# A change to a kernel

A Trainium2 kernel in raw Bass. Each change is traced through the code before it is run; then its result is given, and at the end why.

## The inputs

From the reference program:

~~~python
kernel_name = 'mk_xattn_ffn_d1_seqx_r4_1a51a3'
~~~

The reference program's inputs, by name, type and shape:

~~~text
x: float32 [4, 512, 512]
ctx_2048: float32 [4, 512, 512]
L0_xattn_Wh: float32 [4, 128, 128]
L0_xattn_wg_w: float32 [512, 512]
L0_xattn_wo_w: float32 [512, 512]
L0_xattn_gn_gamma: float32 [512]
L0_xattn_gn_beta: float32 [512]
L0_ffn_Wg: float32 [16, 512]
L0_ffn_W1: float32 [16, 352, 512]
L0_ffn_W3: float32 [16, 352, 512]
L0_ffn_W2: float32 [16, 512, 352]
L0_ffn_Ws1: float32 [704, 512]
L0_ffn_Ws3: float32 [704, 512]
L0_ffn_Ws2: float32 [512, 704]
~~~

## The kernel

This version passes the check below. Parts that the changes do not touch are left out, as marked.

~~~python
from contextlib import ExitStack
import concourse.bass as bass
from concourse import mybir
ALU = mybir.AluOpType
ACT = mybir.ActivationFunctionType
F32 = mybir.dt.float32
F32R = mybir.dt.float32r
BF16 = mybir.dt.bfloat16
I32 = mybir.dt.int32
U32 = mybir.dt.uint32
AX = mybir.AxisListType.X
P = 128
B, S, D = 4, 512, 512
H, HD = 4, 128
KT = D // P
# ... lines 16 to 19 left out
NT = TOK // P
# ... lines 21 to 25 left out
XR = 4
# ... lines 27 to 30 left out
W13 = KT * 2 * INTER
WCOL = W13 + IC * D
# ... lines 33 to 50 left out
def pipeline(eng, tiles, parts, ramp=2, ring=2, each_pass=None):
    most = max(a for a, _ in parts)
    least = min(a for a, _ in parts)
    lo = min(max(0, ramp - least), tiles)
    hi = max(lo, tiles - max(0, most))
    hi -= (hi - lo) % ring
    def peeled(s):
        for ahead, fn in parts:
            t = s + ahead
            if 0 <= t < tiles:
                fn(t, t % ring, t // ring)
    for s in range(-max(0, most), lo):
        peeled(s)
    if hi > lo:
        with eng.Fori(0, (hi - lo) // ring) as j:
            if each_pass:
                each_pass(j)
            for u in range(ring):
                for ahead, fn in parts:
                    t = lo + u + ahead
                    fn(ring * j + t, t % ring, j + t // ring)
    for s in range(hi, tiles - min(0, least)):
        peeled(s)
# ... lines 74 to 105 left out
def xattn_moe(nc, x, heads, wg, wo, gn, wr, wexp, tables, qdecay, out):
    outer = ExitStack()
    with outer:
        def psum(name, shape, dt):
            return outer.enter_context(nc.psum_tensor(name, shape, dt))
        def sem(name):
            return outer.enter_context(nc.semaphore(name))
        def keep(name, shape, dt):
            return outer.enter_context(nc.sbuf_tensor(name, shape, dt))
        const = keep("const", [P, C_ALL], F32)
        cbf = keep("cbf", [P, 2, P], BF16)
        res = keep("res", [P, NT * D], F32)
        xnT = res[:, :].rearrange("p (h n) -> p h n", h=H)
        x1 = res[:, :].rearrange("p (t n) -> p t n", t=NT)
        with ExitStack() as parts:
            q_hi = parts.enter_context(nc.sbuf_tensor("q_hi", [P, B, S], F32R))
            q_lo = parts.enter_context(nc.sbuf_tensor("q_lo", [P, B, S], F32R))
            parts.enter_context(nc.sbuf_tensor("raw_keep", [P, WCOL - 2 * B * S + KT * D], F32))
# ... lines 124 to 128 left out
        with ExitStack() as front:
            wg_hi = front.enter_context(nc.sbuf_tensor("wg_hi", [P, KT, D], F32R))
            wg_lo = front.enter_context(nc.sbuf_tensor("wg_lo", [P, KT, D], F32R))
        with ExitStack() as early:
            def sb1(name, shape, dt):
                return early.enter_context(nc.sbuf_tensor(name, shape, dt))
# ... lines 135 to 143 left out
            gate_out = sb1("gate_out", [P, 2, D], F32)
            w_sum, v_sum = gate_out[:, 0, :], gate_out[:, 1, :]
            wg_sb = sb1("wg_sb", [P, KT, D], F32)
            xq = sb1("xq", [P, XR, D], F32)
        with ExitStack() as routing:
            routing.enter_context(nc.sbuf_tensor("whi_first", [P, WCOL], F32))
            def sb4(name, shape, dt):
                return routing.enter_context(nc.sbuf_tensor(name, shape, dt))
# ... lines 152 to 161 left out
        with ExitStack() as late:
            late.enter_context(nc.sbuf_tensor("heads_keep", [P, KT * D + B * S + 2 * HCOL + AT_COL + HD + H * S + B + 2 * D], F32))
            wo_hi = late.enter_context(nc.sbuf_tensor("wo_hi", [P, KT, D], F32R))
            wo_lo = late.enter_context(nc.sbuf_tensor("wo_lo", [P, KT, D], F32R))
# ... lines 166 to 168 left out
        with ExitStack() as front:
            xn_hi = front.enter_context(nc.sbuf_tensor("xn_hi", [P, 2, KT, P], F32R))
            xn_lo = front.enter_context(nc.sbuf_tensor("xn_lo", [P, 2, KT, P], F32R))
        with ExitStack() as mid:
            def sb2(name, shape, dt):
                return mid.enter_context(nc.sbuf_tensor(name, shape, dt))
            o_sb = sb2("o_sb", [P, NT, D], F32)
            xin = sb2("xin", [P, 2, D], F32)
            gin = sb2("gin", [P, 2, D], F32)
            gn_sb = sb2("gn_sb", [P, 2, D], F32)
            wr_sb = sb2("wr_sb", [P, KT, E], F32)
            zero = sb2("zero", [P, D], F32)
            st1 = sb2("st1", [P, 2, 6], F32)
            mv1 = sb2("mv1", [P, 2, 2], F32)
            sd1 = sb2("sd1", [P, 2, 2], F32)
# ... lines 184 to 190 left out
            xr = sb2("xr", [P, XR, D], F32)
            xT = sb2("xT", [P, 2, KT, P], F32R)
            xT_lo = sb2("xT_lo", [P, 2, KT, P], F32R)
            xT2 = sb2("xT2", [P, 2, KT, P], F32)
        def sb3(name, shape, dt):
            return keep(name, shape, dt)
        xg = sb3("xg", [P, XG, D], F32)
        xhi = sb3("xhi", [P, 2, KT * P], F32R)
        xlo = sb3("xlo", [P, 2, KT * P], F32R)
# ... lines 200 to 212 left out
        packf = sb3("packf", [1, NR // XG], F32)
        packed = sb3("packed", [1, NR // XG], I32)
        ecmp = sb3("ecmp", [1, NR, E], F32)
        ysb = sb3("ysb", [P, 2, D], F32)
        scat = sb3("scat", [P, XR, D], F32)
        hhi.append(sb3("hhi_odd", [P, IC * P], F32R))
        hlo.append(sb3("hlo_odd", [P, IC * P], F32R))
        hrow = sb3("hrow", [P, 2, IC * P], F32)
        hblk = sb3("hblk", [P, XG, IC * P], F32)
        wo_sb = raw[:, 1, 0:KT * D].rearrange("p (k n) -> p k n", k=KT)
        gate_gamma, gate_beta = head_in[:, 0, 2 * S:3 * S], head_in[:, 0, 3 * S:4 * S]
        gath = raw[:, :, :].rearrange("p a n -> p (a n)")[:, 0:GR * TOPK * D].rearrange("p (r k n) -> p r k n", r=GR, k=TOPK)
        ps = psum("ps", [P, 8, 512], F32)
        gate_d = nc.dram_tensor("gate_d", [TOK, D], F32, kind="Internal").ap()
        xn_d = nc.dram_tensor("xn_d", [TOK, D], F32, kind="Internal").ap()
        xslot_d = nc.dram_tensor("xslot_d", [NR * P, D], F32, kind="Internal").ap()
        yslot_d = nc.dram_tensor("yslot_d", [NR * P, D], F32, kind="Internal").ap()
        h_d = nc.dram_tensor("h_d", [XG * P, IC * P], F32, kind="Internal").ap()
        qdec_loaded = sem("qdec_loaded")
        c_loaded, t_loaded, w3_loaded = sem("c_loaded"), sem("t_loaded"), sem("w3_loaded")
        w1_loaded = [sem(f"w1_loaded{c}") for c in range(KT)]
        x_loaded = [sem(f"x_loaded{r}") for r in range(XR)]
# ... lines 235 to 240 stand in the diff
        s1_gate = sem("s1_gate")
        gate_stored = [sem(f"gate_stored{p}") for p in range(2)]
        head_loaded = [sem(f"head_loaded{p}") for p in range(2)]
        g_mm, g_ready, v_mm, v_ready, q_mm, q_ready = (sem(n) for n in ("g_mm", "g_ready", "v_mm", "v_ready", "q_mm", "q_ready"))
        s_mm, s_abs, at_max, at_ready, o_mm, o_ready = (sem(n) for n in ("s_mm", "s_abs", "at_max", "at_ready", "o_mm", "o_ready"))
        v_rest, q_high, q_rest, c_high, c_rest, at_high, at_rest = (
            sem(n) for n in ("v_rest", "q_high", "q_rest", "c_high", "c_rest", "at_high", "at_rest"))
        sum_c, sum_w, sum_mm, sum_ready = (sem(n) for n in ("sum_c", "sum_w", "sum_mm", "sum_ready"))
        o_inv = sem("o_inv")
        o_stats, o_aggr, o_std, o_rstd = (sem(n) for n in ("o_stats", "o_aggr", "o_std", "o_rstd"))
        gate_loaded = [sem(f"gate_loaded{p}") for p in range(2)]
        x3_loaded = [sem(f"x3_loaded{p}") for p in range(2)]
        o_normed, o_gamma, o_beta, gated = (sem(n) for n in ("o_normed", "o_gamma", "o_beta", "gated"))
        gate_affine, o_gated = sem("gate_affine"), sem("o_gated")
        a_tr, a_xT, a_lo, a_mm = (sem(n) for n in ("a_tr", "a_xT", "a_lo", "a_mm"))
        wo_high, wo_low = sem("wo_high"), sem("wo_low")
        x1_ready, l_stats, l_aggr, l_std, l_rstd, xn_ready = (sem(n) for n in ("x1_ready", "l_stats", "l_aggr", "l_std", "l_rstd", "xn_ready"))
        b_tr, b_xT, r_mm, r_ready = (sem(n) for n in ("b_tr", "b_xT", "r_mm", "r_ready"))
        xn_stored = [sem(f"xn_stored{r}") for r in range(XR)]
        rt, rt_low, rt_exp, rt_sel, rt_mm, rt_slots, rt_done = (sem(n) for n in ("rt", "rt_low", "rt_exp", "rt_sel", "rt_mm", "rt_slots", "rt_done"))
        raw_loaded = [sem(f"raw_loaded{p}") for p in range(2)]
# ... lines 262 to 293 left out
        def _(sp):
            sp.dma_start(xq[:, 0, :], rows(x, 0)).then_inc(x_loaded[0], 16)
            sp.dma_start(const[:, 0:C_REST], tables[:, 0:C_REST]).then_inc(c_loaded, 16)
            sp.dma_start(xq[:, 1, :], rows(x, 1)).then_inc(x_loaded[1], 16)
            for c in range(KT):
                sp.dma_start(wg_sb[:, c, :], wg[c * P:(c + 1) * P, :]).then_inc(w1_loaded[c], 16)
            def load_x(t, r, turn):
                if type(t) is int and t < 2:
                    return
                sp.wait_ge(s1_tr, t + 1)
                sp.dma_start(xq[:, r, :], rows(x, t)).then_inc(x_loaded[r], 16)
# ... lines 305 to 310 left out
            pipeline(sp, NT, [(3, load_x), (-2, store_gate)], ring=XR)
            sp.dma_start(wo_sb, wo.rearrange("(k p) n -> p k n", p=P)).then_inc(w3_loaded, 16)
            sp.dma_start(gn_sb[:, :, :], gn[None, :, :].to_broadcast([P, 2, D])).then_inc(w3_loaded, 16)
# ... lines 314 to 320 left out
            for c in range(NR // 8):
                sp.dma_start(xslot_d[c * 8 * P:(c + 1) * 8 * P, :].rearrange("(p r) n -> p r n", p=P),
                             zero[:, None, :].to_broadcast([P, 8, D])).then_inc(zeroed, 16)
            for c in range(NT * TOPK // 8, NR // 8):
                sp.dma_start(yslot_d[c * 8 * P:(c + 1) * 8 * P, :].rearrange("(p r) n -> p r n", p=P),
                             zero[:, None, :].to_broadcast([P, 8, D])).then_inc(y_zeroed, 16)
# ... lines 327 to 352 left out
            pipeline(sp, NT, [(3, load_gate), (-2, store_xn), (1, load_x3), (0, first_tiles)], ramp=NT, ring=B)
# ... lines 354 to 371 left out
            pipeline(sp, NT, [(XG, next_tile), (3, load_scat)], ring=XG)
            sp.wait_ge(zeroed, 16 * (NR // 8))
            sp.wait_ge(rt_done, 1)
            def load_slots(t, r, turn):
# ... lines 376 to 379 left out
                elif type(t) is int and t == NL:
                    for i in range(XR):
                        sp.wait_ge(scattered[i], 16 * TOPK * (NT // XR))
                load_tile(NT, xslot_d)(t, r, turn)
            def load_h(t, r, turn):
                if type(t) is int and t == NR - 1:
                    return
                hold(sp, h_stored[r], 16 * (turn + 1))
                if type(t) is not int or t >= XG:
                    hold(sp, h_tr, NT + t - XG + 1)
                sp.dma_start(hblk[:, r, :], h_d[r * P:(r + 1) * P, :]).then_inc(h_loaded[r], 16)
            sp.wait_ge(y_zeroed, 16 * (NR - NT * TOPK) // 8)
            stream(sp, [(NR, True, [(-1, load_h), (XG + 1, load_slots), (-3, store_y)], None),
                        (NT, False, [(0, None), (XG + 1, load_tile(NT + NR, xn_d)), (-4, store_out)], None)], XG)
            for p in range(2):
                sp.wait_ge(out_stored[p], 16 * (NT // 2))
        @block.gpsimd
        def _(pool):
            def load_weights(p, o):
                pool.dma_start(raw[:, p, :].rearrange("p (c n) -> p c n", c=PIECES), wexp[o, :, :, :].rearrange("c p n -> p c n")).then_inc(raw_loaded[p], 16)
            def load_head(h):
                pool.wait_ge(s_mm, ST * (h - 1))
                pool.dma_start(head_in[:, h % 2, :], heads[h, :, :]).then_inc(head_loaded[h % 2], 16)
            def load_quarter(h, q):
# ... lines 404 to 409 stand in the diff
                for q in range(4):
                    pool.wait_ge(s1_tr, XR + 2 + 4 * h + q)
                    load_quarter(h, q)
            pool.dma_start(qdec[:, :, :], qdecay[None, :, :].to_broadcast([P, H, S])).then_inc(qdec_loaded, 16)
            def diagonal(h, j):
                pool.wait_ge(at_max, ST * h + j + 1)
                blk = at_sb[:, AT_OFF[j]:AT_OFF[j] + P]
                pool.affine_select(out=blk, in_=blk, compare_op=ALU.is_ge, fill=0.0, base=0,
                                   pattern=[[1, P]], channel_multiplier=-1).then_inc(at_ready, 1)
            def at_remainder(h, j):
                blk = slice(AT_OFF[j], AT_OFF[j] + S - P * j)
                pool.wait_ge(at_high, ST * h + j + 1)
                pool.tensor_tensor(at_lo[:, blk], at_sb[:, blk], at_hi[:, blk].bitcast(F32), ALU.subtract).then_inc(at_rest, 1)
            def ctx_remainder(h):
                for b in range(B):
                    cols = slice(b * S, (b + 1) * S)
                    pool.wait_ge(c_high, B * h + b + 1)
                    pool.tensor_tensor(ctx_lo[:, cols], head_in[:, h % 2, cols], ctx_hi[:, cols].bitcast(F32), ALU.subtract).then_inc(c_rest, 1)
            def q_remainder(h):
                for b in range(B):
                    pool.wait_ge(q_high, B * h + b + 1)
                    pool.tensor_tensor(q_lo[:, b, :], q_sb[:, b, :], q_hi[:, b, :].bitcast(F32), ALU.subtract).then_inc(q_rest, 1)
            def first_gates():
# ... lines 433 to 435 left out
                pool.tensor_tensor(gate_gamma, gin[:, 0, :], gn_sb[:, 0, :], ALU.mult).then_inc(gate_affine, 1)
                pool.tensor_tensor(gate_beta, gin[:, 0, :], gn_sb[:, 1, :], ALU.mult).then_inc(gate_affine, 1)
                pool.sem_inc(o_gamma, 1)
                pool.sem_inc(o_beta, 1)
            def wo_remainder(h):
                pool.wait_ge(wo_high, h + 1)
                pool.tensor_tensor(wo_lo[:, h, :], wo_sb[:, h, :], wo_hi[:, h, :].bitcast(F32), ALU.subtract).then_inc(wo_low, 1)
# ... lines 443 to 460 left out
            def split(o, p, half, before):
                up, down = slice(0, W13), slice(W13, WCOL)
# ... lines 463 to 468 left out
                pool.tensor_tensor(wlo[:, p, up], raw[:, p, up], whi[:, p, up].bitcast(F32), ALU.subtract).then_inc(w13_ready, 1)
# ... lines 470 to 472 left out
                pool.tensor_tensor(wlo[:, p, down], raw[:, p, down], whi[:, p, down].bitcast(F32), ALU.subtract).then_inc(w2_ready, 1)
# ... lines 474 to 477 left out
            def affine(t, p, half):
                hold(pool, o_normed, t + 1)
                pool.tensor_tensor(o_sb[:, bass.ds(t, 1), :], o_sb[:, bass.ds(t, 1), :], gn_sb[:, 0:1, :], ALU.mult).then_inc(o_gamma, 1)
                hold(pool, o_gamma, t + 1)
                pool.tensor_tensor(o_sb[:, bass.ds(t, 1), :], o_sb[:, bass.ds(t, 1), :], gn_sb[:, 1:2, :], ALU.add).then_inc(o_beta, 1)
            def first_low(t):
                pool.wait_ge(first_hi, t + 1)
                at = slice(t * PIECE, (t + 1) * PIECE)
                pool.tensor_tensor(wlo[:, 0, at], raw[:, 0, at], whi[:, 0, at].bitcast(F32), ALU.subtract).then_inc(first_lo, 1)
# ... lines 487 to 489 left out
            for t in range(1, NT):
                if t == B:
                    pool.wait_ge(wo_low, KT)
# ... lines 493 to 533 left out
            pipeline(pool, NW - 4, [(0, set_on)])
# ... lines 535 to 539 left out
            for t in range(NT):
                if 1 <= t < GR:
                    pool.wait_ge(gathered[t - 1], 16 * TOPK)
                if t >= GR:
                    pool.wait_ge(mm1, 2 + NT + NR + t - 2)
                    pool.wait_ge(comb, TOPK * (t - GR + 1))
                for k in range(TOPK):
                    pool.indirect_dma_start(
                        out=gath[:, t % GR, k, :], out_offset=None, in_=yslot_d,
                        in_offset=bass.IndirectOffsetOnAxis(ap=sloti[:, t * TOPK + k:t * TOPK + k + 1], axis=0)).then_inc(gathered[t % GR], 16)
        @block.scalar
        def _(act):
            act.sem_inc(s1_gate, 2)
            act.sem_inc(y_out, 2)
            act.wait_ge(zero_ready, 1)
            act.activation(sd3[:, 0, 0:1], zero[:, 0:1], ACT.Sqrt).then_inc(warm, 1)
            act.wait_ge(c_loaded, 16)
            def wg_split(ks):
                for k in ks:
                    act.wait_ge(w1_loaded[k], 16)
                    act.activation(wg_hi[:, k, :], wg_sb[:, k, :], ACT.Copy).then_inc(wg_high, 1)
            def std_1(t, p, half):
# ... lines 562 to 571 stand in the diff
                act.activation(xn_hi[:, p, :, :], ps[:, p, :], ACT.Copy).then_inc(s1_xT, 1)
            def keep_1(t, p, half):
                act.wait_ge(s1_xlo, t + 1)
                act.activation(xnT[:, :, bass.ds(t * P, P)], ps[:, p, :].rearrange("p (k n) -> p k n", k=KT), ACT.Copy).then_inc(s1_xnT, 1)
            def relu_1(t, p, half):
                act.wait_ge(s1_mm, 2 + t + 1)
                if type(t) is not int or t >= 2:
                    act.wait_ge(gate_stored[p], 16 * half)
                act.activation(gate_out[:, p, :], ps[:, 2 + p, :], ACT.Relu).then_inc(s1_gate, 1)
            def evac_1_on(t, p, half):
                if type(t) is not int or t:
                    evac_1(t, p, half)
            def ctx_high(h, batches=range(B)):
                act.wait_ge(head_loaded[h % 2], 64 + 16 * (h // 2))
                act.wait_ge(s_mm, ST * h)
                for b in batches:
                    cols = slice(b * S, (b + 1) * S)
                    act.activation(ctx_hi[:, cols], head_in[:, h % 2, cols], ACT.Copy).then_inc(c_high, 1)
# ... lines 590 to 596 stand in the diff
                    act.activation(q_hi[:, b, :], q_sb[:, b, :], ACT.Copy).then_inc(q_high, 1)
            def at_rounded(h, j):
                blk = slice(AT_OFF[j], AT_OFF[j] + S - P * j)
                act.wait_ge(at_ready, ST * h + j + 1)
                act.activation(at_hi[:, blk], at_sb[:, blk], ACT.Copy).then_inc(at_high, 1)
            def values_high(h, blocks):
                for tt in blocks:
                    act.wait_ge(v_mm, ST * h + tt + 1)
                    act.activation(v_hi[:, tt, :], ps[:, V_BANK[tt], :], ACT.Copy).then_inc(v_ready, 1)
            def head(h, p, half):
                act.wait_ge(o_mm, ST * h)
                values_high(h, (0, 1) if h + 1 == H else range(ST))
                act.wait_ge(w3_loaded, 48)
                act.activation(wo_hi[:, h, :], wo_sb[:, h, :], ACT.Copy).then_inc(wo_high, 1)
                for j in range(ST):
                    act.wait_ge(s_mm, ST * h + j + 1)
                    n = S - P * j
                    act.activation(at_sb[:, AT_OFF[j]:AT_OFF[j] + n], ps[:, 4 + j % 2, 0:n], ACT.Abs,
                                   scale=const[:, bass.ds(C_KDEC + h * ST + j, 1)]).then_inc(s_abs, 1)
                    if j == 1:
                        act.wait_ge(sum_mm, h + 1)
                        act.wait_ge(o_ready, ST * h)
                        act.activation(v_sum, ps[:, 6, :], ACT.Copy).then_inc(sum_ready, 1)
# ... lines 620 to 659 left out
            def first_high(slot):
                def fn(t, p, half):
                    if slot and type(t) is int and t == 0:
                        act.wait_ge(raw_loaded[1], 16)
                    act.activation(whi[:, slot, bass.ds(t * PIECE, PIECE)], raw[:, slot, bass.ds(t * PIECE, PIECE)], ACT.Copy).then_inc(first_hi, 1)
                return fn
            def evac_a(t, p, half):
# ... lines 667 to 669 left out
                act.activation(xT[:, p, :, :], ps[:, p, :], ACT.Copy).then_inc(a_xT, 1)
# ... lines 671 to 680 left out
            def evac_b(t, p, half):
# ... lines 682 to 684 left out
                act.activation(xT2[:, p, :, :], ps[:, 4 + p, :], ACT.Copy).then_inc(b_xT, 1)
            def std_3(t, p, half):
                act.wait_ge(l_aggr, t + 1)
                act.activation(sd1[:, p, 0:1], mv1[:, p, 1:2], ACT.Sqrt, bias=const[:, C_EPS:C_EPS + 1]).then_inc(l_std, 1)
# ... lines 689 to 698 left out
            def x_high(base):
                def fn(t, p, half):
                    act.wait_ge(x_tr, XG + base + t + 1)
                    act.wait_ge(mm1, base + t + 1)
                    act.activation(xhi[:, p, :], ps[:, p, :], ACT.Copy).then_inc(x_hi, 1)
                return fn
            def keep_tile(t, p):
                act.wait_ge(r_mm, t + 1)
                act.activation(logits[:, bass.ds(t, 1), :], ps[:, 6 + p:7 + p, 0:E], ACT.Copy).then_inc(r_ready, 1)
# ... lines 708 to 716 left out
            pipeline(act, NT, [(1, evac_on), (4, norm_ahead), (0, std_late), (0, std_3), (-2, evac_b_on), (0, first_high(0)), (-3, keep_logits), (0, early)])
# ... lines 718 to 726 left out
            def h_high(base):
                def fn(t, p, half):
# ... lines 729 to 733 left out
                    act.activation(hhi[p][:, :], ps[:, 4, 0:IC * P], ACT.Copy).then_inc(h_hi, 1)
# ... lines 735 to 738 left out
            def y_evac(t, p, half):
# ... lines 740 to 746 left out
                act.activation(ysb[:, p, :], ps[:, 5 + p, :], ACT.Copy).then_inc(y_out, 1)
# ... lines 748 to 770 left out
            def store_h(t, r, turn):
                if type(t) is int and t == NR - 1:
                    return
                hold(act, h_ready, NT + t + 1)
                if type(t) is not int or t >= XG:
                    hold(act, h_loaded[r], 16 * turn)
                act.dma_start(h_d[r * P:(r + 1) * P, :].rearrange("a b -> (a b)").rearrange("(q t n) -> t q n", q=NQ, t=P),
                              hrow[:, r % 2, :].rearrange("t (q n) -> t q n", q=NQ)).then_inc(h_stored[r], 16)
            def by_two(fn):
                return lambda t, r, turn: fn(t, r % 2, 2 * turn + r // 2)
            def high_first(t, r, turn):
                if type(t) is int and t < XG:
                    by_two(h_high(NT))(t, r, turn)
            def high_later(t, r, turn):
                if type(t) is not int or t >= XG:
                    by_two(h_high(NT))(t, r, turn)
            pipeline(act, NT, [(1, x_high_on), (0, silu_on), (0, h_high(0)), (0, second_high), (0, exponents), (0, expert_high)], ramp=12)
            stream(act, [(NR, True, [(0, by_two(silu_g(NT))), (0, store_h), (-2, high_first), (2, by_two(x_high_e)), (-2, high_later), (-3, by_two(y_evac))], None),
                         (NT, True, [(0, by_two(silu_g(NT + NR))), (0, None), (-1, by_two(h_high(NT + NR))), (2, by_two(x_high(NT + NR))), (0, None), (0, None)], None)], XG)
        @block.tensor
        def _(pe):
            pe.sem_inc(s1_tr, XR)
# ... lines 793 to 800 stand in the diff
                    mm = pe.transpose(dst[:, k * P:(k + 1) * P], src[:, k * P:(k + 1) * P], ident)
                mm.then_inc(done, 1)
            def tr_1(t, r, turn):
                p = r % 2
                pe.wait_ge(s1_xn, t + 1)
                if type(t) is not int or t >= 2:
# ... lines 807 to 827 stand in the diff
                mm.then_inc(s1_mm, 1)
            def gram(h):
                wT = head_in[:, h % 2, HC_WT:HC_WT + HD]
                pe.wait_ge(head_loaded[h % 2], 64 + 16 * (h // 2))
                pe.wait_ge(v_rest, ST * h)
                pe.matmul(ps[:, g_bank(h), 0:HD], wT, wT, start=True, stop=True).then_inc(g_mm, 1)
            def first_gram(t, r, turn):
                if type(t) is int and t == NT - 2:
                    gram(0)
            pipeline(pe, NT, [(1, tr_1_on), (0, first_gram), (0, gate_1)], ring=XR)
            def queries(h):
                pe.wait_ge(g_ready, h + 1)
                for b in range(B):
                    if h == 0:
                        pe.wait_ge(s1_xnT, ST * (b + 1))
                    else:
                        pe.wait_ge(q_ready, B * h + max(b - 1, 0))
                    pe.matmul(ps[:, q_bank(h, b), :], g_sb[:, :], xnT[:, h:h + 1, b * S:(b + 1) * S],
                              start=True, stop=True).then_inc(q_mm, 1)
            def values(h):
                pe.wait_ge(v_rest, ST * h)
                if h == 0:
                    pe.wait_ge(s1_gate, 2 + NT)
                    pe.wait_ge(s1_xnT, NT)
# ... lines 852 to 865 left out
            def scores(h):
                ctxT = head_in[:, h % 2, 0:TOK]
                for j in range(ST):
                    pe.wait_ge(s_abs, ST * h + max(j - 1, 0))
                    dst = ps[:, 4 + j % 2, 0:S - P * j]
                    for b in range(B):
                        blk, mine = slice(b * S + j * P, b * S + (j + 1) * P), slice(P * j, S)
# ... lines 873 to 886 left out
            def products(h, before_last=None):
                pe.wait_ge(sum_ready, h + 1)
                for i in range(ST):
# ... lines 890 to 894 left out
                    for j in range(i + 1):
                        blk = slice(AT_OFF[j] + (i - j) * P, AT_OFF[j] + (i - j + 1) * P)
# ... lines 897 to 900 left out
            def tr_a(t, r, turn):
# ... lines 902 to 907 left out
                transposes(ps[:, p, :], o_sb[:, t, :], KT, a_tr)
            def first_tr_a():
# ... lines 910 to 912 left out
                transposes(ps[:, 0, :], o_sb[:, 0, :], KT, a_tr)
# ... lines 914 to 927 left out
            def proj(t, r, turn):
# ... lines 929 to 932 left out
                elif t == 0:
                    pe.wait_ge(wo_low, KT)
                for k in range(KT):
                    pe.matmul(ps[:, 2 + p, :], xT[:, p, k, :], wo_hi[:, k, :], start=(k == 0), stop=False)
                    pe.matmul(ps[:, 2 + p, :], xT[:, p, k, :], wo_lo[:, k, :], start=False, stop=False)
                    mm = pe.matmul(ps[:, 2 + p, :], xT_lo[:, p, k, :], wo_hi[:, k, :], start=False, stop=(k == KT - 1))
                mm.then_inc(a_mm, 1)
            def tr_b(t, r, turn):
# ... lines 941 to 944 left out
                transposes(ps[:, 4 + p, :], xr[:, r, :], KT, b_tr)
            def router(t, r, turn):
# ... lines 947 to 950 left out
                elif t == 0:
                    pe.wait_ge(o_ready, ST * H)
                for k in range(KT):
                    mm = pe.matmul(ps[:, 6 + p, 0:E], xT2[:, p, k, :], wr_sb[:, k, :], start=(k == 0), stop=(k == KT - 1))
                mm.then_inc(r_mm, 1)
            def up(base, which, halves=(0, 1)):
                def fn(t, r, turn):
# ... lines 958 to 962 left out
                    elif 1 in halves:
# ... lines 964 to 971 left out
                    for m in halves:
# ... lines 973 to 977 left out
                        for k in range(KT):
# ... lines 979 to 983 left out
                            mm = pe.matmul(ps[:, bank, 0:INTER], xl, wh, start=False, stop=(k == KT - 1))
# ... lines 985 to 995 left out
            pipeline(pe, NT, [(1, tr_a), (0, proj), (-2, tr_b_on), (-3, router_on)], ramp=NT, ring=XR)
# ... lines 997 to 1011 left out
            def down(base, which):
                def fn(t, r, turn):
# ... lines 1014 to 1022 left out
                    for k in range(IC):
                        c = W13 + k * D
                        hh, hl = hhi[p][:, k * P:(k + 1) * P], hlo[p][:, k * P:(k + 1) * P]
                        wh, wl = whi[:, a, c:c + D], wlo[:, a, c:c + D]
# ... lines 1027 to 1050 left out
            def up_on(t, r, turn):
# ... lines 1052 to 1054 left out
                elif type(t) is not int or t:
# ... lines 1056 to 1065 left out
            pipeline(pe, NT, [(-1, down_on), (0, tr_h(0)), (1, up_on)], ring=XG, ramp=3)
            stream(pe, [(NR, True, [(0, None), (-2, down(NT, routed)), (2, up_e)], load_words),
                        (NT, True, [(0, tr_h(NT + NR)), (-1, down(NT + NR, last)), (2, up(NT + NR, last))], None)], XG)
        @block.vector
        def _(dve):
            def stats_1(t, r, turn):
                p = r % 2
                hold(dve, x_loaded[r], 16 * (turn + 1))
                dve.bn_stats(st1[:, p, :], xq[:, r, :]).then_inc(s1_stats, 1)
                hold(dve, s1_stats, t + 1)
                dve.bn_aggr(mv1[:, p, :], st1[:, p, :]).then_inc(s1_aggr, 1)
            def norm_1(t, r, turn):
                p = r % 2
                dve.wait_ge(s1_std, t + 1)
                dve.reciprocal(sd1[:, p, 1:2], sd1[:, p, 0:1]).then_inc(s1_rstd, 1)
                dve.wait_ge(s1_rstd, t + 1)
                dve.tensor_scalar(xq[:, r, :], xq[:, r, :], mv1[:, p, 0:1], sd1[:, p, 1:2], ALU.subtract, ALU.mult).then_inc(s1_xn, 1)
            def low_1(t, r, turn):
                p = r % 2
                dve.wait_ge(s1_xT, t + 1)
                if type(t) is not int or t >= 2:
                    dve.wait_ge(s1_mm, t + 1)
                dve.tensor_tensor(xn_lo[:, p, :, :], ps[:, p, :].rearrange("p (k n) -> p k n", k=KT),
                                  xn_hi[:, p, :, :].bitcast(F32), ALU.subtract).then_inc(s1_xlo, 1)
            def wg_rest(k):
# ... lines 1091 to 1111 stand in the diff
            def gram(h):
                dve.wait_ge(g_mm, h + 1)
                dve.wait_ge(q_mm, B * h)
                dve.tensor_copy(g_sb[:, :], ps[:, g_bank(h), 0:HD]).then_inc(g_ready, 1)
            def queries(h):
                dve.wait_ge(s_mm, ST * h)
                for b in range(B):
                    dve.wait_ge(q_mm, B * h + b + 1)
                    dve.tensor_tensor(q_sb[:, b:b + 1, :], ps[:, q_bank(h, b):q_bank(h, b) + 1, :], qdec[:, h:h + 1, :], ALU.mult).then_inc(q_ready, 1)
            def context_sum(h):
                dve.wait_ge(head_loaded[h % 2], 64 + 16 * (h // 2))
                dve.wait_ge(sum_w, B * h)
                dve.tensor_reduce(ctx_sum[:, :], head_in[:, h % 2, 0:TOK].rearrange("p (b s) -> p b s", b=B), AX, ALU.add).then_inc(sum_c, 1)
            def scores(h):
                for j in range(ST):
                    dve.wait_ge(s_abs, ST * h + j + 1)
                    blk = at_sb[:, AT_OFF[j]:AT_OFF[j] + S - P * j]
                    dve.tensor_scalar(blk, blk, 1.0, 0.0, ALU.subtract, ALU.max).then_inc(at_max, 1)
                    if j == 1 and h + 1 < H:
                        gram(h + 1)
            def products(h, i):
                if i == 0:
                    dve.wait_ge(sum_ready, h + 1)
                mine = slice(B * i, B * (i + 1))
# ... lines 1136 to 1146 left out
            def rstd_o(i):
                mine = slice(B * i, B * (i + 1))
                dve.wait_ge(o_std, i + 1)
                dve.reciprocal(sd3[:, 1, mine], sd3[:, 0, mine]).then_inc(o_inv, 1)
                dve.wait_ge(o_inv, i + 1)
                dve.scalar_tensor_tensor(sd3[:, 2, mine], mv3[:, mine, 0], -1.0, sd3[:, 1, mine], ALU.mult, ALU.mult).then_inc(o_rstd, 1)
            def gate_o(t, p, half):
                dve.wait_ge(o_beta, t + 1)
                dve.wait_ge(gate_loaded[p], 16 * (half + 1))
                dve.tensor_tensor(o_sb[:, bass.ds(t, 1), :], gin[:, p:p + 1, :], o_sb[:, bass.ds(t, 1), :], ALU.mult).then_inc(gated, 1)
            def values_rest(h, blocks=range(ST)):
                for tt in blocks:
                    dve.wait_ge(v_ready, ST * h + tt + 1)
                    dve.tensor_tensor(v_lo[:, tt, :], ps[:, V_BANK[tt], :], v_hi[:, tt, :].bitcast(F32), ALU.subtract).then_inc(v_rest, 1)
            def first_centred():
                dve.wait_ge(gate_affine, 2)
                dve.wait_ge(o_aggr, 1)
                dve.scalar_tensor_tensor(gin[:, 0, :], o_sb[:, 0, :], mv3[:, 0, 0:1], gate_gamma, ALU.subtract, ALU.mult).then_inc(o_gated, 1)
            def first_scaled():
                dve.wait_ge(o_rstd, 1)
                dve.wait_ge(o_gated, 1)
                dve.scalar_tensor_tensor(o_sb[:, 0, :], gin[:, 0, :], sd3[:, 1, 0:1], gate_beta, ALU.mult, ALU.add).then_inc(gated, 1)
            def a_low(t, r, turn):
                p, half = r % 2, 2 * turn + r // 2
                dve.wait_ge(a_xT, t + 1)
                dve.tensor_tensor(xT_lo[:, p, :, :], ps[:, p, :].rearrange("p (k n) -> p k n", k=KT), xT[:, p, :, :].bitcast(F32),
                                  ALU.subtract).then_inc(a_lo, 1)
# ... lines 1174 to 1221 left out
            def second_low(t):
                dve.wait_ge(first_hi, NT + t + 1)
                at = slice(t * PIECE, (t + 1) * PIECE)
                dve.tensor_tensor(wlo[:, 1, at], raw[:, 1, at], whi[:, 1, at].bitcast(F32), ALU.subtract).then_inc(first_lo, 1)
            def norm_x1(t, r, turn):
# ... lines 1227 to 1233 left out
                dve.bn_aggr(mv1[:, p, :], st1[:, p, :]).then_inc(l_aggr, 1)
            def norm_x2(t, r, turn):
                p, half = r % 2, 2 * turn + r // 2
                dve.wait_ge(l_std, t + 1)
                dve.reciprocal(sd1[:, p, 1:2], sd1[:, p, 0:1]).then_inc(l_rstd, 1)
# ... lines 1239 to 1243 left out
                dve.tensor_scalar(xr[:, r:r + 1, :], x1[:, bass.ds(t, 1), :], mv1[:, p, 0:1], sd1[:, p, 1:2],
                                  ALU.subtract, ALU.mult).then_inc(xn_ready, 1)
# ... lines 1246 to 1250 left out
            def h_mult(base):
                def fn(t, p, half):
                    dve.wait_ge(silu, base + t + 1)
                    dve.wait_ge(h_tr, base + t)
                    dve.tensor_tensor(hx[:, 0:INTER], ps[:, 3, 0:INTER], sg[:, :], ALU.mult).then_inc(h_ready, 1)
                return fn
            def x_turn(base):
                def fn(t, r, turn):
# ... lines 1259 to 1262 left out
                    dve.transpose(ps[:, p, :], xg[:, r, :].rearrange("p (c k j) -> p k c j", c=NQ, k=KT)).then_inc(x_tr, 1)
                return fn
            def x_low(base):
                def fn(t, r, turn):
                    p = r % 2
                    dve.wait_ge(x_hi, base + t + 1)
                    dve.tensor_tensor(xlo[:, p, :], ps[:, p, :], xhi[:, p, :].bitcast(F32), ALU.subtract).then_inc(x_lo, 1)
                return fn
            def h_low(base):
                def fn(t, r, turn):
# ... lines 1273 to 1276 left out
                    dve.tensor_tensor(hlo[p][:, :], ps[:, 4, 0:IC * P], hhi[p][:, :].bitcast(F32), ALU.subtract).then_inc(h_lo, 1)
# ... lines 1278 to 1282 left out
            def h_row(base):
                def fn(t, r, turn):
# ... lines 1285 to 1294 left out
                    elif t < 2:
# ... lines 1296 to 1298 left out
                    dve.tensor_tensor(hrow[:, r % 2, 0:INTER], ps[:, 3, 0:INTER], sg[:, :], ALU.mult).then_inc(h_ready, 1)
# ... lines 1300 to 1330 left out
            def part(q):
                return slice(PART * q, PART * (q + 1))
# ... lines 1333 to 1336 left out
            def r_beaten(q):
# ... lines 1338 to 1341 left out
                step(dve.tensor_tensor(ties[:, part(q), :], ties[:, part(q), :], const[:, None, C_LG:C_LG + G * G].to_broadcast([P, PART, G * G]), ALU.mult))
                step(dve.tensor_tensor(beats[:, part(q), :], beats[:, part(q), :], ties[:, part(q), :], ALU.add))
            def r_groups(q):
                step(dve.tensor_reduce(flat(gkeep, q), grouped(beats, q), AX, ALU.add))
                step(dve.tensor_scalar(gkeep[:, part(q), :], gkeep[:, part(q), :], TOPG - 0.5, OUT, ALU.is_gt, ALU.mult))
# ... lines 1347 to 1360 left out
            def r_places():
# ... lines 1362 to 1370 left out
                step(dve.tensor_tensor(tc, ntile[:, 0, None, :].to_broadcast([P, E, E]),
                                       const[:, C_LT:C_LT + E * E].rearrange("p (a b) -> p a b", a=E), ALU.mult))
                step(dve.tensor_reduce(ntile[:, 1, :], tc, AX, ALU.add))
                step(dve.tensor_scalar(ntile[:, 1, :], ntile[:, 1, :], total[:, 0, 1:2], None, ALU.add))
                step(dve.scalar_tensor_tensor(slot[:, :].rearrange("p (t e) -> p t e", t=NT), ntile[:, 1, None, :].to_broadcast([P, NT, E]),
                                              float(P), ps[:, 7, 0:NT * E].rearrange("p (t e) -> p t e", t=NT), ALU.mult, ALU.add))
            def r_slots(a, b):
                step(dve.tensor_tensor(pick[:, a:b, :].rearrange("p t (k e) -> p t k e", k=TOPK), hot[:, a:b, :, :],
                                       slot[:, a * E:b * E].rearrange("p (t e) -> p t e", e=E)[:, :, None, :].to_broadcast([P, b - a, TOPK, E]),
                                       ALU.mult))
                step(dve.tensor_reduce(slotf[:, a * TOPK:b * TOPK], pick[:, a:b, :].rearrange("p t (k e) -> p (t k) e", k=TOPK), AX, ALU.add))
                dve.tensor_copy(sloti[:, a * TOPK:b * TOPK], slotf[:, a * TOPK:b * TOPK]).then_inc(rt_slots, 1)
            def r_shifted():
                first = top8[:, :, 0:1]
                step(dve.tensor_tensor(score[:, :, :], logits[:, :, :], first.to_broadcast([P, NT, E]), ALU.subtract))
                dve.tensor_tensor(top8f[:, :, 0:TOPK], top8[:, :, 0:TOPK], first.to_broadcast([P, NT, TOPK]), ALU.subtract).then_inc(rt_low, 1)
            def r_weights():
                dve.wait_ge(rt_exp, 2)
                step(dve.tensor_reduce(total[:, 0, :], score[:, :, :], AX, ALU.add))
                step(dve.reciprocal(total[:, 1, :], total[:, 0, :]))
                step(dve.tensor_tensor(top8[:, :, 0:TOPK], top8f[:, :, 0:TOPK], total[:, 1, :, None].to_broadcast([P, NT, TOPK]), ALU.mult))
            def r_tables():
# ... lines 1393 to 1399 left out
                step(dve.tensor_scalar(tabf[:, NRP + E + 1:NRP + E + 1 + NL], const[0:1, C_TILE:C_TILE + NL], total[0:1, 0, 1:2], float(16 * (NT - TOPK)),
                                       ALU.is_ge, ALU.mult))
                step(dve.tensor_scalar(tabf[:, NRP + E + 1:NRP + E + 1 + NL], tabf[:, NRP + E + 1:NRP + E + 1 + NL], float(16 * TOPK), None, ALU.add))
                step(dve.memset(tabf[:, NR:NRP], 0.0))
                step(dve.tensor_scalar(ecmp[:, 0:NR // 2, 0], const[0:1, C_TILE:C_TILE + NR:2], ntile[0:1, 0, E - 1:E], 16.0, ALU.is_lt, ALU.mult))
                step(dve.tensor_reduce(tabf[:, NRP + E:NRP + E + 1], ecmp[:, 0:NR // 2, 0], AX, ALU.add))
                step(dve.tensor_scalar(ecmp[:, 0:NR // 2, 0], const[0:1, C_TILE + 1:C_TILE + NR:2], ntile[0:1, 0, E - 1:E], 16.0, ALU.is_lt, ALU.mult))
                step(dve.tensor_reduce(tabf[:, NRP + E + 1 + NL:NTAB], ecmp[:, 0:NR // 2, 0], AX, ALU.add))
            def r_packed():
# ... lines 1409 to 1411 left out
                step(dve.scalar_tensor_tensor(packf[:, :], entry[3], 32.0, entry[2], ALU.mult, ALU.add))
                step(dve.scalar_tensor_tensor(packf[:, :], packf[:, :], 32.0, entry[1], ALU.mult, ALU.add))
                step(dve.scalar_tensor_tensor(packf[:, :], packf[:, :], 32.0, entry[0], ALU.mult, ALU.add))
# ... lines 1415 to 1480 left out
            pipeline(dve, NT, [(2, gate_ahead), (1, low_on), (0, stats_late), (0, norm_x1), (-1, norm_x2), (-3, between)], ramp=NT, ring=XR)
# ... lines 1482 to 1499 left out
            def combine(quarter):
                def fn(s, r, turn):
                    begin, end = (max(0, min(TOPK * NT, ((4 * u + v) - 4 * LAG) * PACE // 8)) for u, v in ((s, quarter), (s, quarter + 1)))
                    for n in range(begin, end):
# ... lines 1504 to 1509 left out
                        dve.scalar_tensor_tensor(x1[:, t:t + 1, :], gath[:, t % GR, k:k + 1, :], top8[:, t:t + 1, k],
                                                 x1[:, t:t + 1, :], ALU.mult, ALU.add).then_inc(comb, 1)
# ... lines 1512 to 1519 left out
            pipeline(dve, NT, [(2, x_turn_on), (1, x_low_on), (0, h_mult_on), (0, route_1), (0, route_2), (-1, first_row), (-1, add_shared(0)), (0, h_low_on),
# ... lines 1521 to 1546 left out
def kernel(**inputs):
# ... lines 1548 to 1550 left out
    x = np.ascontiguousarray(inputs["x"]).reshape(TOK, D)
    ctxT = np.ascontiguousarray(inputs["ctx_2048"]).reshape(TOK, D).T.reshape(H, HD, TOK)
# ... lines 1553 to 1555 left out
    def pieces(w1, w3, w2, turned):
        def blocked(w):
            return w.T.reshape(NQ, KT, Q, INTER).transpose(1, 0, 2, 3).reshape(KT, P, INTER)
        up = np.stack([blocked(w1), blocked(w3)], axis=2)
        down = np.zeros((IC * P, D), w2.dtype)
        down[:INTER] = w2.T
        if turned:
            down = down.reshape(NQ, IC, Q, D).transpose(1, 0, 2, 3).reshape(IC * P, D)
        return np.concatenate([up.transpose(1, 0, 2, 3).reshape(P, W13),
                               down.reshape(IC, P, D).transpose(1, 0, 2).reshape(P, IC * D)], axis=1)
# ... lines 1566 to 1578 left out
    out = nc.dram_tensor("y_out", (B, S, D), F32, kind="ExternalOutput").ap()
# ... lines 1580 to 1582 left out
~~~

## The check

Each version is built for the chip and then run in the instruction-level simulator with its race detector on. The run must end, and the outputs must be finite and agree with the reference within bounds. A version can fail by a data race, a semaphore race, a deadlock, NaN or inf, wrong values, a read of memory that it has not written, or a refusal by the build. The simulator fills memory that was never written with NaN and refuses most reads of bytes that still belong to an earlier tile. The race detector takes semaphore waits and drains, with what follows from them, as order. Queue order serves between TensorE's matmuls and transposes, except in the row-tile case below; on another engine it does not order a compute instruction's write after an earlier compute instruction's read, whatever the distance. It also counts as data races, when nothing orders them, two engines on one PSUM bank and 32-partition quadrant, reads included; two matmuls from different row tiles of one tiling mode into one bank and quadrant; and two Pool instructions in which different Q7 cores both read or both write the same 16 partitions, the cores being counted from each operand's start partition. A wait on an engine's compute instruction covers its earlier compute instructions. Most reads of SBUF or PSUM bytes last written under another tensor's name are refused, padding included.

## Change 1, to the kernel above

~~~diff
--- before.py
+++ after.py
@@ -235,6 +235,7 @@
         cbf_ready, zero_ready, zeroed, y_zeroed = sem("cbf_ready"), sem("zero_ready"), sem("zeroed"), sem("y_zeroed")
         s1_stats, s1_aggr, s1_std, s1_rstd, s1_xn = (sem(f"s1_{n}") for n in ("stats", "aggr", "std", "rstd", "xn"))
         s1_tr = sem("s1_tr")
+        part_xn, part_tr, part_xT, part_low, wg_low_pool = (sem(f"s1_{n}") for n in ("part_xn", "part_tr", "part_xT", "part_low", "wg_low_pool"))
         s1_xT, s1_xlo, s1_xnT = sem("s1_xT"), sem("s1_xlo"), sem("s1_xnT")
         wg_high, wg_low, warm = sem("wg_high"), sem("wg_low"), sem("warm")
         s1_mm = sem("s1_mm")
@@ -404,6 +405,8 @@
                 cols = slice(HCOL // 4 * q, HCOL // 4 * (q + 1))
                 pool.dma_start(head_in[:, h, cols], heads[h, :, cols]).then_inc(head_loaded[h], 16)
             pool.memset(zero[:, :], 0.0).then_inc(zero_ready, 1)
+            pool.wait_ge(wg_high, 3)
+            pool.tensor_tensor(wg_lo[:, 2, :], wg_sb[:, 2, :], wg_hi[:, 2, :].bitcast(F32), ALU.subtract).then_inc(wg_low_pool, 1)
             pool.wait_ge(t_loaded, 16)
             pool.tensor_copy(cbf[:, :, :], const[:, C_UP:C_UP + 2 * P].rearrange("p (a n) -> p a n", a=2)).then_inc(cbf_ready, 1)
             for h in range(2):
@@ -562,10 +565,15 @@
                 act.wait_ge(s1_aggr, t + 1)
                 act.activation(sd1[:, p, 0:1], mv1[:, p, 1:2], ACT.Sqrt, bias=const[:, C_EPS:C_EPS + 1]).then_inc(s1_std, 1)
                 if type(t) is int and t == 0:
+                    act.wait_ge(part_tr, 1)
+                    act.activation(xn_hi[:, 0, 0:KT // 2, :], ps[:, 0, 0:D // 2], ACT.Copy).then_inc(part_xT, 1)
                     wg_split((0,))
+                    act.wait_ge(s1_tr, XR + 1)
+                    act.activation(xn_hi[:, 0, KT // 2:KT, :], ps[:, 0, D // 2:D], ACT.Copy).then_inc(s1_xT, 1)
+                    wg_split((1, 2))
                 if type(t) is int and t == 1:
-                    evac_1(0, 0, 0)
-                    wg_split((1, 2, 3))
+                    wg_split((3,))
+                    keep_1(0, 0, 0)
             def evac_1(t, p, half):
                 act.wait_ge(s1_tr, XR + t + 1)
                 act.wait_ge(s1_mm, t + 1)
@@ -590,7 +598,10 @@
             def first_ctx(t, p, half):
                 if type(t) is int and NT - 3 <= t < NT:
                     ctx_high(0, ((0, 1), (2,), (3,))[t - NT + 3])
-            pipeline(act, NT, [(0, evac_1_on), (2, std_1), (-1, relu_1), (0, keep_1), (0, first_ctx)])
+            def keep_1_on(t, p, half):
+                if type(t) is not int or t:
+                    keep_1(t, p, half)
+            pipeline(act, NT, [(0, evac_1_on), (2, std_1), (-1, relu_1), (0, keep_1_on), (0, first_ctx)])
             def queries_high(h):
                 for b in range(B):
                     act.wait_ge(q_ready, B * h + b + 1)
@@ -793,8 +804,9 @@
             pe.sem_inc(s1_mm, 2)
             pe.sem_inc(mm1, 2)
             pe.wait_ge(zero_ready, 1)
-            for i in range(3):
+            for i in range(2):
                 pe.matmul(ps[:, 7, :], zero[:, 0:P], zero[:, :], start=True, stop=True)
+            pe.matmul(ps[:, 7, 0:D // 2], zero[:, 0:P], zero[:, 0:D // 2], start=True, stop=True)
             pe.wait_ge(c_loaded, 16)
             def transposes(dst, src, n, done):
                 for k in range(n):
@@ -807,21 +819,33 @@
                     pe.wait_ge(s1_xlo, t - 1)
                     pe.wait_ge(s1_xnT, t - 1)
                 transposes(ps[:, p, :], xq[:, r, :], KT, s1_tr)
+            def first_tr_1():
+                pe.wait_ge(part_xn, 1)
+                transposes(ps[:, 0, 0:D // 2], xq[:, 0, 0:D // 2], KT // 2, part_tr)
+                pe.wait_ge(s1_xn, 1)
+                transposes(ps[:, 0, D // 2:D], xq[:, 0, D // 2:D], KT // 2, s1_tr)
+                pe.matmul(ps[:, 7, 0:D // 2], zero[:, 0:P], zero[:, 0:D // 2], start=True, stop=True)
+            def tr_1_on(t, r, turn):
                 if type(t) is int and t == 0:
-                    for i in range(2):
-                        pe.matmul(ps[:, 7, :], zero[:, 0:P], zero[:, :], start=True, stop=True)
-            def tr_1_on(t, r, turn):
-                if type(t) is not int or t != 1:
+                    first_tr_1()
+                elif type(t) is not int or t > 2:
                     tr_1(t, r, turn)
             def gate_1(t, r, turn):
                 p = r % 2
-                pe.wait_ge(s1_xlo, t + 1)
+                if type(t) is int and t == 0:
+                    pe.wait_ge(part_low, 1)
+                else:
+                    pe.wait_ge(s1_xlo, t + 1)
                 pe.wait_ge(s1_gate, t + 1)
                 for k in range(KT):
+                    if type(t) is int and t < 2 and k == 2:
+                        tr_1(t + 1, t + 1, 0)
                     if type(t) is int and t == 0:
-                        pe.wait_ge(wg_low, k + 1)
                         if k == 2:
-                            tr_1(1, 1, 0)
+                            pe.wait_ge(s1_xlo, 1)
+                            pe.wait_ge(wg_low_pool, 1)
+                        else:
+                            pe.wait_ge(wg_low, min(k, 2) + 1)
                     pe.matmul(ps[:, 2 + p, :], xn_hi[:, p, k, :], wg_hi[:, k, :], start=(k == 0), stop=False)
                     pe.matmul(ps[:, 2 + p, :], xn_hi[:, p, k, :], wg_lo[:, k, :], start=False, stop=False)
                     mm = pe.matmul(ps[:, 2 + p, :], xn_lo[:, p, k, :], wg_hi[:, k, :], start=False, stop=(k == KT - 1))
@@ -1091,21 +1115,34 @@
                 dve.wait_ge(wg_high, k + 1)
                 dve.tensor_tensor(wg_lo[:, k, :], wg_sb[:, k, :], wg_hi[:, k, :].bitcast(F32), ALU.subtract).then_inc(wg_low, 1)
             def norm_1_on(t, r, turn):
-                if type(t) is not int or t >= 2:
+                if type(t) is not int or t >= 3:
                     stats_1(t, r, turn)
                     norm_1(t, r, turn)
             def low_1_on(t, r, turn):
-                if type(t) is not int or t >= 1:
+                if type(t) is not int or t >= 2:
                     low_1(t, r, turn)
+            def first_norm(cols, done):
+                dve.tensor_scalar(xq[:, 0, cols], xq[:, 0, cols], mv1[:, 0, 0:1], sd1[:, 0, 1:2], ALU.subtract, ALU.mult).then_inc(done, 1)
             stats_1(0, 0, 0)
-            norm_1(0, 0, 0)
+            dve.wait_ge(s1_std, 1)
+            dve.reciprocal(sd1[:, 0, 1:2], sd1[:, 0, 0:1]).then_inc(s1_rstd, 1)
+            dve.wait_ge(s1_rstd, 1)
+            first_norm(slice(0, D // 2), part_xn)
+            first_norm(slice(D // 2, D), s1_xn)
             stats_1(1, 1, 0)
+            dve.wait_ge(part_xT, 1)
+            dve.tensor_tensor(xn_lo[:, 0, 0:KT // 2, :], ps[:, 0, 0:D // 2].rearrange("p (k n) -> p k n", k=KT // 2),
+                              xn_hi[:, 0, 0:KT // 2, :].bitcast(F32), ALU.subtract).then_inc(part_low, 1)
             wg_rest(0)
-            low_1(0, 0, 0)
+            dve.wait_ge(s1_xT, 1)
+            dve.tensor_tensor(xn_lo[:, 0, KT // 2:KT, :], ps[:, 0, D // 2:D].rearrange("p (k n) -> p k n", k=KT // 2),
+                              xn_hi[:, 0, KT // 2:KT, :].bitcast(F32), ALU.subtract).then_inc(s1_xlo, 1)
             wg_rest(1)
             norm_1(1, 1, 0)
-            wg_rest(2)
             wg_rest(3)
+            stats_1(2, 2, 0)
+            low_1(1, 1, 0)
+            norm_1(2, 2, 0)
             pipeline(dve, NT, [(0, low_1_on), (2, norm_1_on)], ring=XR)
             dve.sem_inc(x_tr, XG)
             dve.wait_ge(qdec_loaded, 16)
~~~

### Trace

1. The diff, in order:
   - Semaphores: five new ones are made: part_xn, part_tr, part_xT, part_low and wg_low_pool.
   - Pool: computes `wg_lo[:, 2, :]` after wg_high 3, incrementing wg_low_pool, before the cbf copy.
   - ACT `std_1`, t=0: copies `ps[:, 0, 0:D // 2]` to xn_hi k=0..1, splits wg 0, copies `ps[:, 0, D // 2:D]` to xn_hi k=2..3, then splits wg 1 and 2. At t=1 it splits wg 3 and runs `keep_1(0, 0, 0)`.
   - ACT pipeline: `keep_1_on` skips t=0.
   - PE: warm-up matmuls in bank 7 are shortened. `first_tr_1` transposes tile 0 in two halves into bank 0. tr_1 for t=1 and t=2 moves inside gate_1(0) and gate_1(1) at k=2. Waits in gate_1 change.
   - DVE: tile 0's norm is cut in two, tile 0's remainder is cut in two, wg_rest(2) goes, and stats/low/norm for tiles 1 and 2 are reordered.

2. Pool `wg_lo[:, 2, :]`. Inputs are wg_sb k=2 (DMA, waited by ACT through w1_loaded[2]) and wg_hi k=2 (ACT, third wg_high increment). `pool.wait_ge(wg_high, 3)` covers both, since ACT had waited for the DMA. All operands are in SBUF, which GpSimd can access. PE reads it after `pe.wait_ge(wg_low_pool, 1)` at k=2. This is ordered.

3. DVE counts for wg_low. wg_rest runs for 0, 1 and 3, giving values 1, 2 and 3. PE waits `min(k, 2) + 1`: 1 at k=0, 2 at k=1, 3 at k=3. The third increment is wg_rest(3), the one k=3 needs. The counts match.

4. Is there a cycle of waits at the start?
   - DVE stats_1(0) gives s1_aggr 1. ACT std_1(0) gives s1_std 1. DVE does the reciprocal and both half norms, so part_xn 1 and s1_xn 1.
   - PE transposes both halves: part_tr 1 and s1_tr 5 (initial 4).
   - ACT copies the first half (part_xT 1), splits wg 0, waits s1_tr 5, copies the second half (s1_xT 1), and splits 1 and 2 (wg_high 3).
   - DVE stats_1(1) gives s1_aggr 2, then part_low 1, wg_low 1, s1_xlo 1, wg_low 2.
   - ACT std_1(1) needs s1_aggr 2, gives s1_std 2, splits 3 (wg_high 4), and keep_1(0) needs s1_xlo 1.
   - DVE norm_1(1) gives s1_xn 2, then wg_rest(3), then stats_1(2) gives s1_aggr 3. x_loaded[2] needs only s1_tr 3, already met by the initial 4.
   - PE gate_1(0) at k=2 runs tr_1(1) with s1_xn 2, so s1_tr 6. ACT std_1(2), then evac_1(1) with s1_tr 6 and s1_mm 2 (initial 2), so s1_xT 2. DVE low_1(1) gives s1_xlo 2, then norm_1(2) uses s1_std 3.
   - PE gate_1(1) needs s1_xlo 2. At k=2, tr_1(2) needs s1_xn 3, s1_xlo 1 and s1_xnT 1, all reached.
   No deadlock shows on the printed lines.

5. Do the pipelines skip or repeat a tile? PE: lo is 2, so s=-1, 0, 1 are peeled. tr_1_on is called with ints 0, 1 and 2: 0 goes to first_tr_1, and 1 and 2 are skipped because gate_1 does them. At s=2 the loop handles tile 3. DVE: lo is 2, so norm_1_on sees 0..3 as ints and runs 3; low_1_on skips 0 and 1 and starts at 2 in the loop. ACT: keep_1_on skips only 0. Each tile is processed once.

6. DVE small buffers. stats_1(2) rewrites st1[:, 0] and mv1[:, 0]. The bn_aggr write is preceded by `hold(dve, s1_stats, t + 1)`; where that waits, it covers DVE's earlier reads by the half norms. The earlier bn_aggr read of st1[:, 0] is covered by the s1_rstd 1 wait. Only `hold`'s body is out of sight. No suspicion remains on the printed waits.

7. PSUM bank 0. `ps` is `[P, 8, 512]` F32, so `ps[:, 0, :]` is 512 × 4 = 2048 bytes per partition, exactly one bank. Columns 0..255 and 256..511 therefore share bank 0, on all four quadrants. The Trainium skill's PSUM page states that a different address in the same bank and quadrant still collides, and that ACT with DVE reads collide too.

8. Is ACT's first-half read ordered with PE's second-half write?
   - PE: `transposes(ps[:, 0, 0:D // 2], ..., part_tr)`, then `pe.wait_ge(s1_xn, 1)`, then `transposes(ps[:, 0, D // 2:D], ..., s1_tr)`.
   - ACT: `act.wait_ge(part_tr, 1)`, then reads `ps[:, 0, 0:D // 2]`, incrementing part_xT.
   For the ACT read to come before the second transposes, PE would need part_xT, directly or through s1_xn. s1_xn 1 comes from `first_norm(slice(D // 2, D), s1_xn)`, which DVE issues after the holds of stats_1(0) and the waits s1_std 1 and s1_rstd 1, none of them for part_xT. DVE's wait for part_xT comes later, after stats_1(1). ACT's s1_std increment comes before its copy.
   For the reverse order, ACT would need s1_tr 5 before the copy, but `act.wait_ge(s1_tr, XR + 1)` stands after it, following wg_split((0,)). Neither order exists: PE writes bank 0 while ACT may read bank 0.

9. Could the old code have allowed this? Old tile 0 waited for s1_tr 5 before evac_1, low_1 waited s1_xT, and keep_1 waits s1_xlo. Each access to the bank was chained to the previous one. The chain is broken only by the halves.

10. Further pairs in bank 0. DVE's part_low subtraction reads columns 0..255 after part_xT; ACT reads columns 256..511 after s1_tr 5. ACT does not wait for part_low, so two reading engines on one bank are unordered as well. The part_low read is likewise unordered with PE's second transposes, because DVE has not waited s1_tr at that point. The second remainder waits s1_xT 1, and keep_1(0) waits s1_xlo 1, so those later reads are ordered.

11. Other banks. Bank 7 warm-up writes are PE only here. tr_1(1) inside gate_1(0) writes bank 1 while the gate group accumulates in bank 2, so no accumulation bits are disturbed. tr_1(2) writes bank 0 after s1_xlo 1 and s1_xnT 1, which follow the remaining readers of tile 0. Columns written twice are not involved, so values alone would come out right.

12. Weighing: counts, data sources and waits for progress hold up. Splitting tile 0 within one PSUM bank leaves PE writes and ACT and DVE reads of bank 0 with no order, at the first tile, on every schedule as far as order goes. The forecast is a data race, first met between the second-half transposes and ACT's first-half copy.

Verdict before the run: it fails with a data race (chance of passing: 5 in 100).

### Result

The version failed with a data race.

~~~text
PsumBankConflict: PSUM bank conflict (core 0): Activation READ(ps) and the earlier PE WRITE(ps) both use PSUM bank 0, partitions 0-31, and nothing orders them: the earlier instruction is PE instruction #7 and engine Activation is only synchronized with PE instructions through #5.
Prior Instruction I-3381 :  PE Matmult out=[dt.float32@ps_set+384:[[4096, 128], [1, 128]]] in=[dt.float32@const_set:[[786, 128], [1, 128]], dt.float32@xq_set+384:[[2048, 128], [1, 128]]] start_tensor_calc=True stop_tensor_calc=True is_transpose=True tile_size=(128, 128) tile_position=(0, 0)  update:S[s1_tr]++1
Current Instruction I-2206 : ACT Activation wait:S[s1_part_tr]>=1 out=[dt.float32r@xn_hi_set:[[1024, 128], [1, 256]]] in=[dt.float32@ps_set:[[4096, 128], [1, 256]], 0, 1, 0] func=ActivationFunctionType.Copy  update:S[s1_part_xT]++1
~~~

## Trying a fix

Step 8 found this: PE #7 is a transpose of the second half, writing `ps` from offset 384, incrementing `s1_tr`; Activation, waiting only `s1_part_tr` 1, is synchronized through #5. Step 10's pairs share the cause. Giving the first half bank 4 separates all three while retaining the overlap.

~~~diff
--- before.py
+++ after.py
@@ -567,5 +567,5 @@
                 if type(t) is int and t == 0:
                     act.wait_ge(part_tr, 1)
-                    act.activation(xn_hi[:, 0, 0:KT // 2, :], ps[:, 0, 0:D // 2], ACT.Copy).then_inc(part_xT, 1)
+                    act.activation(xn_hi[:, 0, 0:KT // 2, :], ps[:, 4, 0:D // 2], ACT.Copy).then_inc(part_xT, 1)
                     wg_split((0,))
                     act.wait_ge(s1_tr, XR + 1)
@@ -574,5 +574,7 @@
                 if type(t) is int and t == 1:
                     wg_split((3,))
-                    keep_1(0, 0, 0)
+                    act.wait_ge(s1_xlo, 1)
+                    act.activation(xnT[:, 0:KT // 2, 0:P], ps[:, 4, 0:D // 2].rearrange("p (k n) -> p k n", k=KT // 2), ACT.Copy)
+                    act.activation(xnT[:, KT // 2:KT, 0:P], ps[:, 0, D // 2:D].rearrange("p (k n) -> p k n", k=KT // 2), ACT.Copy).then_inc(s1_xnT, 1)
             def evac_1(t, p, half):
                 act.wait_ge(s1_tr, XR + t + 1)
@@ -822,5 +824,5 @@
             def first_tr_1():
                 pe.wait_ge(part_xn, 1)
-                transposes(ps[:, 0, 0:D // 2], xq[:, 0, 0:D // 2], KT // 2, part_tr)
+                transposes(ps[:, 4, 0:D // 2], xq[:, 0, 0:D // 2], KT // 2, part_tr)
                 pe.wait_ge(s1_xn, 1)
                 transposes(ps[:, 0, D // 2:D], xq[:, 0, D // 2:D], KT // 2, s1_tr)
@@ -1132,5 +1134,5 @@
             stats_1(1, 1, 0)
             dve.wait_ge(part_xT, 1)
-            dve.tensor_tensor(xn_lo[:, 0, 0:KT // 2, :], ps[:, 0, 0:D // 2].rearrange("p (k n) -> p k n", k=KT // 2),
+            dve.tensor_tensor(xn_lo[:, 0, 0:KT // 2, :], ps[:, 4, 0:D // 2].rearrange("p (k n) -> p k n", k=KT // 2),
                               xn_hi[:, 0, 0:KT // 2, :].bitcast(F32), ALU.subtract).then_inc(part_low, 1)
             wg_rest(0)
~~~

Each half now has its own chain in its own bank: PE, ACT, DVE, then the keep copy after `s1_xlo` 1. `s1_xnT` still rises once, after both keep copies, and `tr_1(2)` waits for it, so later PE writes to banks 0 and 4 follow every reader. The risk is an unseen early user of bank 4, or a hidden fault in the reordered tiles or in the Pool remainder. The printed waits make both unlikely. Chance of passing: 88 in 100.

The patched version passed the check.

The run confirms that nothing in the simulator conflicts on bank 4 and that the counts hold; the patched version was not run on a chip. The patch cures the fault and keeps the overlap. It gives up bank 4 at the start and the single keep copy of tile 0. `pe.wait_ge(part_low, 1)` before the second transposes would, by the printed waits, order all three pairs instead, losing that overlap; that variant was not run.

## Why change 1 failed

The rule that decides is in the stated check and in the Trainium skill's PSUM page: bank and quadrant count, not address. Before the change one `transposes` call filled tile 0's bank, and every reader waited for its end. On a chip the harm comes wherever the accesses overlap: that page reports `PSUM_COLLISION` and mostly wrong read data, even for disjoint columns. The chip timing here was not run.

The trace in hindsight. The forecast was right. Step 8 decided it, naming the pair that the message reports; step 7's 2048 bytes recount correctly.

Step 11 is false for a chip in "so values alone would come out right": the PSUM page says that a read colliding with a TensorE write mostly returns wrong data, disjoint columns included.

Step 10's further pairs, DVE's `part_low` read against PE's second transposes and against ACT's second copy, hold in the code but are not named by the message. The patched version has neither, since the first half lies in bank 4.

Step 6 leans on `hold`, whose body is left out. The patched version keeps those lines and passed. That pass likewise bears out steps 3 to 5 on counts and progress in the simulator.

Step 1 is wrong that tr_1 for t=1 moves into gate_1(0): the removed lines already ran `tr_1(1, 1, 0)` there at k=2, after the `wg_low` wait. The change puts it before the waits at k=2, and only t=2 is newly moved. The verdict does not rest on this.

To carry over. When a change splits one PSUM tile into halves so that engines can overlap, check whether both halves lie in one 2 KiB bank on a shared 32-partition quadrant. There any two accesses from different engines among TensorE, ScalarE and VectorE need an order, two reads included, even at disjoint columns; in different banks or on different quadrants they do not collide.
